# A change to a kernel

A Trainium2 kernel in raw Bass. Each change is traced through the code before it is run; then its result is given, and at the end why.

## The inputs

From the reference program:

~~~python
kernel_name = 'mk_cond_resid_d4_seqx_r8_0f8b9c'
~~~

The reference program's inputs, by name, type and shape:

~~~text
x: float32 [8, 128, 512]
itok_B_0_23: int32 [8]
itok_B_0_15: int32 [8]
itok_B_3_7: int32 [8]
itok_Bx16_0_63: int32 [8, 16]
itok_B_207_1644: int32 [8]
L0_cond_W: float32 [512, 512]
L0_cond_b: float32 [512]
L0_cond_lora_As: float32 [32, 512, 16]
L0_cond_lora_Bs: float32 [32, 16, 512]
L1_cond_weight: float32 [16, 512, 512]
L2_cond_A: float32 [8, 512, 16]
L2_cond_B: float32 [8, 16, 512]
L3_cond_Wq: float32 [4096, 512]
L3_cond_Wk: float32 [1024, 512]
L3_cond_Wv: float32 [1024, 512]
L3_cond_Wo: float32 [512, 4096]
L3_cond_q_norm_w: float32 [128]
L3_cond_k_norm_w: float32 [128]
L3_cond_k_cache: float32 [64, 32, 8, 128]
L3_cond_v_cache: float32 [64, 32, 8, 128]
~~~

## The kernel

This version passes the check below. Parts that the changes do not touch are left out, as marked.

~~~python
from contextlib import ExitStack
import numpy as np
import concourse.bass as bass
from concourse import mybir
ALU = mybir.AluOpType
ACT = mybir.ActivationFunctionType
F32 = mybir.dt.float32
F32R = mybir.dt.float32r
I32 = mybir.dt.int32
P = 128
B = 8
HID = 512
# ... lines 13 to 15 left out
HQ, HK, D = 32, 8, 128
GROUP = HQ // HK
PAGES, PSIZE, NPP = 64, 32, 16
CACHE = NPP * PSIZE
CCH = CACHE // P
CH = CCH + 1
KEYS = CACHE + P
ROWS_PER_PAGE = PSIZE // CCH
UNITS = HK * B
# ... lines 25 to 33 stand in the diff
LORA_SCALE = 2.0
NEG = -1e30
# ... lines 36 to 41 left out
def build(nc, x, x_t, ids0, ids1, ids2, table, lens, w0_t, bias0, lora_a, lora_b, w1_t, w2_b, w2_a,
          w_qkvo, q_norm, k_norm, k_rows, v_rows, inv_freq, row_in_table, ident_in, out):
    ctx = ExitStack()
    with ctx:
        def sem(name):
            return ctx.enter_context(nc.semaphore(name))
        def sb(name, shape, dt=F32, scope=ctx):
            return scope.enter_context(nc.sbuf_tensor(name, shape, dt))
        def pb(name, shape, scope=ctx):
# ... lines 51 to 60 left out
        pos = sb("pos", [P, CACHE])
        len_f = sb("len_f", [P, B])
        row_id = sb("row_id", [P, UNITS], I32)
        neg_half = sb("neg_half", [P, GROUP + 1])
        x_s = sb("x_s", [P, 2, HID], F32R)
        k_raw = sb("k_raw", [P, CCH * D])
# ... lines 67 to 73 stand in the diff
        w_rounded = sem("w_rounded")
        x_s_in, k_in, v_in = sem("x_s_in"), sem("k_in"), sem("v_in")
# ... lines 76 to 83 left out
        def weight_low(chunk, raw):
            hi = w_hi_flat[:, bass.ds(w_home(chunk), WCH)]
            lo = w_lo_flat[:, bass.ds(w_home(chunk), WCH)]
            return nc.gpsimd.tensor_tensor(lo, raw, hi.bitcast(F32), ALU.subtract)
        with ExitStack() as p1:
# ... lines 89 to 137 left out
            def psem(name):
                return ctx.enter_context(nc.semaphore(name))
            w0_in = [psem(f"w0_in_{k}") for k in range(KT)]
            ids_in, other_ids_in, bias_in, ident_in_place = (psem(s) for s in ("ids_in", "other_ids_in", "bias_in", "ident_in_place"))
            x_in, xt_in, ab0_in, w1_in, ab2_in = (
                [psem(f"{name}_{which}") for which in ("even", "odd")] for name in ("x_in", "xt_in", "ab0_in", "w1_in", "ab2_in"))
            ones_set = psem("ones_set")
            w0_hi_out, w0_lo_out = psem("w0_hi_out"), psem("w0_lo_out")
            xt_hi_out, xt_lo_out = psem("xt_hi_out"), psem("xt_lo_out")
            base_done, h0_done, h0_out, l0_done, x1_out = (psem(s) for s in ("base_done", "h0_done", "h0_out", "l0_done", "x1_out"))
            t1_done, t1_out, l1_done, x2_out = (psem(s) for s in ("t1_done", "t1_out", "l1_done", "x2_out"))
            t2_done, t2_out, h2_done, h2_out = (psem(s) for s in ("t2_done", "t2_out", "h2_done", "h2_out"))
            l2_done, x3_out, y_out, t3_done = (psem(s) for s in ("l2_done", "x3_out", "y_out", "t3_done"))
            t3_hi, t3_lo, xt_stored = (psem(s) for s in ("t3_hi", "t3_lo", "xt_stored"))
            tab8_set, pool_step, arg_set, trig_done, tables_set = (
                psem(s) for s in ("tab8_set", "pool_step", "arg_set", "trig_done", "tables_set"))
            w_first_in = [psem(f"w_first_in_{which}") for which in ("even", "odd")]
            def one(t, at):
                return t[bass.ds(at, 1)].rearrange("a p k r -> p (a k) r") if len(t.shape) == 4 else t[bass.ds(at, 1)].rearrange("a p c -> (a p) c")
        with ExitStack() as p2:
            mask = sb("mask", [P, KEYS], scope=p2)
            rot_a = sb("rot_a", [P, GROUP + 1, D], scope=p2)
            rot_b = sb("rot_b", [P, GROUP + 1, D], scope=p2)
            rot = sb("rot", [P, GROUP + 1, D], scope=p2)
            key_sum = sb("key_sum", [P, D], scope=p2)
            junk = sb("junk", [P, GROUP + 1, D], scope=p2)
            sq = sb("sq", [P, GROUP + 1], scope=p2)
# ... lines 165 to 184 stand in the diff
            ps_q = pb("ps_q", [P, 512], p2)
            ps_kv = pb("ps_kv", [P, 512], p2)
            ps_o1 = pb("ps_o1", [P, 512], p2)
            ps_o = (ps_o0, ps_o1)
            def psem(name):
                return ctx.enter_context(nc.semaphore(name))
            mask_set = psem("mask_set")
            q_proj, kv_proj = psem("q_proj"), psem("kv_proj")
            sq_done, var_done, rstd_done, gain_done = (psem(s) for s in ("sq_done", "var_done", "rstd_done", "gain_done"))
            key_rotated = psem("key_rotated")
            q_rotated, q_summed, key_summed, key_scaled, rot_turned = (
                psem(s) for s in ("q_rotated", "q_summed", "key_summed", "key_scaled", "rot_turned"))
            qt_hi_out, qt_lo_out = psem("qt_hi_out"), psem("qt_lo_out")
# ... lines 198 to 204 stand in the diff
            MIDDLE = KEYS - (512 - P)
            CUTS = ((KEYS - MIDDLE, KEYS), (0, KEYS - MIDDLE)), ((0, MIDDLE), (MIDDLE, KEYS))
# ... lines 207 to 222 stand in the diff
                @block.sync
                def _(sp):
# ... lines 225 to 282 left out
                    def next_input(u):
                        sp.wait_ge(kv_proj, u)
                        sp.nop(nofuse=True)
                        sp.dma_start(x_s[:, :, :].bitcast(F32), xt_dram[bass.ds(u & 7, 1), :, :, :].rearrange("a p s c -> p (a s) c")).then_inc(x_s_in, 16)
                    def next_weights(n):
# ... lines 288 to 307 stand in the diff
                    def store_out(u):
                        sp.wait_ge(y_added, u + 1)
# ... lines 310 to 321 stand in the diff
                    next_input(1)
                    next_weights(0)
                    sp.wait_ge(xt_stored, 16 * B)
                    step(0, True, True, False, first=True)
                    with sp.Fori(1, UNITS - AHEAD - 1) as n:
# ... lines 327 to 336 stand in the diff
                @block.gpsimd
                def _(pool):
                    steps = [0]
                    def step(ins):
                        steps[0] += 1
                        ins.then_inc(pool_step, 1)
                        pool.wait_ge(pool_step, steps[0])
# ... lines 344 to 375 left out
                    for row, row_set, raw, rows, arrived in ((k_row, k_row_set, k_raw, k_rows, k_in), (v_row, v_row_set, v_raw, v_rows, v_in)):
                        nc.gpsimd.tensor_copy(row[:, :], row_id[:, 0:1]).then_inc(row_set, 1)
                        pool.wait_ge(row_set, 1)
                        nc.gpsimd.indirect_dma_start(
                            raw[:, :], None, rows, bass.IndirectOffsetOnAxis(row[:, 0:1], axis=0)).then_inc(arrived, 16)
                    def load_chunk(j, at):
                        pool.dma_start(w_raw[:, at, :], one(w_qkvo, 2 * j + at)).then_inc(w_first_in[at], 16)
                    def split_chunk(j, at):
                        c = 2 * j + at
                        pool.wait_ge(w_first_in[at], 16 * (j + 1))
                        pool.nop(nofuse=True)
                        weight_high(nc.gpsimd.tensor_copy, c, w_raw[:, at, :]).then_inc(w_rounded, 1)
                        pool.wait_ge(w_rounded, c + 1)
# ... lines 389 to 405 stand in the diff
                        nc.gpsimd.tensor_copy(row[:, :], row_id[:, bass.ds(u, 1)]).then_inc(row_set, 1)
                        pool.wait_ge(row_set, u + 1)
                        pool.nop(nofuse=True)
                        nc.gpsimd.indirect_dma_start(
                            raw[:, :], None, rows, bass.IndirectOffsetOnAxis(row[:, 0:1], axis=0)).then_inc(arrived, 16)
                    def next_keys(u):
                        pool.wait_ge(kc_turned, u)
                        gather(u, k_row, k_row_set, k_raw, k_rows, k_in)
# ... lines 414 to 424 stand in the diff
                    def move_new_value(u, values):
                        pool.wait_ge(vn_out, u + 1)
                        if values:
# ... lines 428 to 434 stand in the diff
                                next_values(n - 1)
# ... lines 436 to 457 stand in the diff
                def _(act):
                    def copy(dst, src):
                        return nc.scalar.activation(dst, src, ACT.Copy)
                    act.dma_start(ids[:, 0, :], ids0).then_inc(ids_in, 16)
                    def input_high(i, s, first=False):
# ... lines 463 to 465 left out
                        copy(xbt_hi[:, :], xbt[:, slot(s), :]).then_inc(xt_hi_out, 1)
# ... lines 467 to 471 left out
                    def first_turned(e, first=False):
# ... lines 473 to 475 left out
                        copy(x1t[:, :], ps_t1[:, :]).then_inc(t1_out, 1)
                    def second_turned(e, first=False):
# ... lines 478 to 480 left out
                        copy(x2t[:, :], ps_t2[:, :]).then_inc(t2_out, 1)
                    def second_low_rank(e, first=False):
# ... lines 483 to 485 left out
                        copy(h2[:, :], ps_h2[0:RANK, 0:P]).then_inc(h2_out, 1)
                    def third_turned(e, first=False):
# ... lines 488 to 490 left out
                        copy(x3t[:, 0, :], ps_t3[:, :]).then_inc(t3_hi, 1)
# ... lines 492 to 511 left out
                    for k in range(KT):
                        act.wait_ge(w0_in[k], 16)
                        copy(w0_hi[:, k, :], w0_raw[:, k, :]).then_inc(w0_hi_out, 1)
# ... lines 515 to 527 left out
                    def copy(dst, src):
                        return nc.scalar.activation(dst, src, ACT.Copy)
                    def square(src, h):
                        nc.scalar.activation(junk[:, h, :], src, ACT.Square, accum_out=sq[:, h:h + 1]).then_inc(sq_done, 1)
                    def query_squares(u, heads, first=False):
                        act.wait_ge(q_rotated, u + 1)
                        if not first:
                            act.wait_ge(var_done, u)
                        for h in heads:
                            square(ps_q[:, h * D:(h + 1) * D], h)
                    def key_squares(u):
                        act.wait_ge(kv_proj, u + 1)
                        square(ps_kv[:, 0:D], GROUP)
                    def scale_key(u):
                        act.wait_ge(key_summed, u + 1)
                        act.wait_ge(rstd_done, u + 1)
                        nc.scalar.activation(rot[:, GROUP, :], key_sum[:, :], ACT.Copy, scale=rstd[:, GROUP:GROUP + 1]).then_inc(key_scaled, 1)
                    def cached_high(u, first=False):
                        act.wait_ge(kc_turned, u + 1)
# ... lines 547 to 556 stand in the diff
                            act.wait_ge(out_proj, u)
# ... lines 558 to 564 stand in the diff
                        nc.scalar.activation(prob[:, h, :], prob[:, h, :], ACT.Exp, bias=low[:, h:h + 1], scale=-1.0,
                                             accum_out=total[:, h:h + 1]).then_inc(exp_done, 1)
# ... lines 567 to 579 stand in the diff
                            place_rest(n - 1, first=not head)
                        exps(n, 0)
# ... lines 582 to 600 stand in the diff
                    second_turned(B - 1)
                    query_squares(0, range(GROUP), first=True)
                    key_squares(0)
                    new_value(0, first=True)
# ... lines 605 to 621 stand in the diff
                def _(pe):
                    def turn(dst, src, done):
                        for k in range(KT):
                            mm = nc.tensor.transpose(dst[:, k * P:(k + 1) * P], src[:, k * P:(k + 1) * P], ident[:, :])
                        mm.then_inc(done, 1)
                    def three(dst, lhs, rhs, first, final):
# ... lines 628 to 706 left out
                    def weight_rows(unit, at, size):
                        home = ((unit >> 3) & 1) * WCOLS + at
                        return w_hi_flat[:, bass.ds(home, size)], w_lo_flat[:, bass.ds(home, size)]
                    def project(dst, u, at, size, products=range(3 * KT)):
                        for i in products:
                            k = i // 3
                            w, w_rest = weight_rows(u, k * WQKV + at, size)
# ... lines 714 to 728 stand in the diff
                        for c in range(CCH):
                            mm = nc.tensor.transpose(ps_x[:, c * P:(c + 1) * P], k_raw[:, c * D:(c + 1) * D], ident[:, :])
                        mm.then_inc(kc_turned, 1)
                    def turn_rotated(u):
                        pe.wait_ge(q_summed, u + 1)
                        pe.wait_ge(key_scaled, u + 1)
                        for h in range(GROUP):
                            nc.tensor.transpose(ps_q[:, h * P:(h + 1) * P], rot[:, h, :], ident[:, :])
                        nc.tensor.transpose(ps_kv[:, 2 * D:3 * D], rot[:, GROUP, :], ident[:, :]).then_inc(rot_turned, 1)
                    def score_pair(n, pair):
                        pe.wait_ge(low_done, GROUP * n + 2 * pair)
                        heads = 2 * pair, 2 * pair + 1
                        def part(h, piece):
                            lo, hi = CUTS[h % 2][piece]
                            q = qt_hi[:, h * P:(h + 1) * P], qt_lo[:, h * P:(h + 1) * P]
                            return three(ps_s[:, score_slot(h) + lo:score_slot(h) + hi], q,
                                         (keys_of(kt_hi, n, lo, hi), keys_of(kt_lo, n, lo, hi)), True, True)
                        for h in heads:
                            part(h, 0)
                        for h in heads:
                            part(h, 1).then_inc(scores, 1)
                    def values(u, first=False):
                        pe.wait_ge(v_in, 16 * (u + 1))
                        pe.wait_ge(vn_moved, u + 1)
                        pe.wait_ge(pt_in, 16 * NB * (u + 1))
                        if not first:
                            pe.wait_ge(ot_lo_out, 2 * u)
                        for pair in (0, 1):
                            if pair == 1 and not first:
                                pe.wait_ge(y_added, u)
                            for c in range(CH):
                                v = v_raw[:, c * D:(c + 1) * D] if c < CCH else v_new[:, :]
                                mm = nc.tensor.matmul(ps_o[pair][:, 0:PAIR], v, turned_probs(c, pair),
                                                      start=c == 0, stop=c == CH - 1)
                            mm.then_inc(pv_done, 1)
                    def put_out(u):
                        pe.wait_ge(ot_lo_out, 2 * u + 2)
                        for h in range(GROUP):
# ... lines 767 to 786 stand in the diff
                    project_queries(0, first=True)
                    project_new_key(0, first=True)
# ... lines 789 to 793 left out
                    turn_rotated(0)
                    pe.wait_ge(x3_out, B)
                    pe.wait_ge(t3_lo, B - 1)
# ... lines 797 to 805 stand in the diff
                @block.vector
                def _(dve):
                    def rest(dst, src, high):
                        return nc.vector.tensor_tensor(dst, src, high.bitcast(F32), ALU.subtract)
                    def input_low(i, s):
                        dve.wait_ge(xt_hi_out, 2 * i + s + 1)
                        rest(xbt_lo[:, :], xbt[:, slot(s), :], xbt_hi[:, :]).then_inc(xt_lo_out, 1)
                    def third_turned(e):
                        dve.wait_ge(t3_hi, e + 1)
                        rest(x3t[:, 1, :], ps_t3[:, :], x3t[:, 0, :]).then_inc(t3_lo, 1)
# ... lines 816 to 827 left out
                    def keep_sum(e):
                        dve.wait_ge(x3_out, e + 1)
                        nc.vector.tensor_copy(y[:, bass.ds(e, 1), :].rearrange("p a c -> p (a c)"), x3[:, :]).then_inc(y_out, 1)
# ... lines 831 to 856 left out
                    for k in range(KT):
                        dve.wait_ge(w0_hi_out, k + 1)
                        rest(w0_lo[:, k, :], w0_raw[:, k, :], w0_hi[:, k, :]).then_inc(w0_lo_out, 1)
# ... lines 860 to 876 left out
                    def rest(dst, src, high):
                        return nc.vector.tensor_tensor(dst, src, high.bitcast(F32), ALU.subtract)
# ... lines 879 to 886 left out
                    def rotate_queries(u, first=False):
                        dve.wait_ge(q_proj, u + 1)
                        if not first:
                            dve.wait_ge(q_summed, u)
                        q = ps_q[:, :].rearrange("p (h d) -> p h d", h=GROUP)
                        nc.vector.tensor_tensor(rot_a[:, 0:GROUP, :], q, cos_q[:, bass.ds(u & 7, 1), :].broadcast_to([P, GROUP, D]), ALU.mult)
                    def rotate_queries_rest(u):
                        q = ps_q[:, :].rearrange("p (h d) -> p h d", h=GROUP)
                        for here, there, sines in halves(u, sin_q, GROUP):
                            ins = nc.vector.tensor_tensor(rot_b[:, 0:GROUP, here], q[:, :, there], sines, ALU.mult)
                        ins.then_inc(q_rotated, 1)
                    def variances(u, first=False):
                        dve.wait_ge(sq_done, (GROUP + 1) * (u + 1))
                        dve.wait_ge(vn_out, u + 1)
                        if not first:
                            dve.wait_ge(rstd_done, u)
                        nc.vector.tensor_scalar(var[:, :], sq[:, :], 1.0 / D, EPS, ALU.mult, ALU.add).then_inc(var_done, 1)
                    def rotate_key(u, first=False):
                        if not first:
                            dve.wait_ge(key_scaled, u)
                        key = ps_kv[:, 0:D].rearrange("p (h d) -> p h d", h=1)
                        nc.vector.tensor_tensor(rot_a[:, GROUP:, :], key, cos_k[:, bass.ds(u & 7, 1), :], ALU.mult)
                        for here, there, sines in halves(u, sin_k, 1):
                            ins = nc.vector.tensor_tensor(rot_b[:, GROUP:, here], key[:, :, there], sines, ALU.mult)
                        ins.then_inc(key_rotated, 1)
                        dve.wait_ge(key_rotated, u + 1)
                        nc.vector.tensor_tensor(key_sum[:, :], rot_a[:, GROUP, :], rot_b[:, GROUP, :], ALU.add).then_inc(key_summed, 1)
                    def gains(u, first=False):
                        dve.wait_ge(rstd_done, u + 1)
                        nc.vector.tensor_scalar(q_gain[:, :], rstd[:, 0:GROUP], -SCALE, None, ALU.mult).then_inc(gain_done, 1)
                    def weights_high(n):
                        dve.wait_ge(w_raw_in, 16 * (n + 1))
                        weight_high(nc.vector.tensor_copy, n + AHEAD, w_raw[:, 0, :]).then_inc(w_rounded, 1)
# ... lines 920 to 926 stand in the diff
                    def out_low(u, pair):
                        dve.wait_ge(ot_hi_out, 2 * u + pair + 1)
                        half = slice(pair * PAIR, (pair + 1) * PAIR)
                        rest(ot_lo[:, half], ps_o[pair][:, 0:PAIR], ot_hi[:, half]).then_inc(ot_lo_out, 1)
                    def lowest(n, h):
                        dve.wait_ge(scores, GROUP * n + h + 1)
                        dve.nop(nofuse=True)
                        nc.vector.tensor_tensor_reduce(
                            out=prob[:, h, :], in0=ps_s[:, score_slot(h):score_slot(h) + KEYS], in1=mask[:, :], scale=q_gain[:, h:h + 1], scalar=3.0e38,
                            op0=ALU.add, op1=ALU.min, accum_out=low[:, h:h + 1]).then_inc(low_done, 1)
                    def inverse(n, h):
                        dve.wait_ge(exp_done, GROUP * n + h + 1)
                        nc.vector.reciprocal(inv[:, h:h + 1], total[:, h:h + 1]).then_inc(inv_done, 1)
                    def add_out(u):
                        dve.wait_ge(out_proj, u + 1)
                        yb = y[:, bass.ds(u & 7, 1), :].rearrange("p a c -> p (a c)")
                        nc.vector.tensor_tensor(yb, ps_o1[:, :], yb, ALU.add).then_inc(y_added, 1)
                    def turn_blocks(n, h, first=False):
# ... lines 945 to 958 stand in the diff
                        if weights:
# ... lines 960 to 985 stand in the diff
                            dve.wait_ge(low_done, GROUP * (n + 1))
                            set_mask(n + 1)
                    dve.wait_ge(tables_set, 1)
                    rotate_queries(0, first=True)
                    rotate_queries_rest(0)
                    rotary_tables(wk_row, wk_signed, cos_k, sin_k)
                    variances(0, first=True)
                    dve.wait_ge(tables_set, 2)
                    rotate_key(0, first=True)
                    dve.wait_ge(x2_out, B)
# ... lines 996 to 1014 stand in the diff
                    out_low(UNITS - 1, 1)
                    add_out(UNITS - 1)
# ... lines 1017 to 1074 left out
~~~

## The check

Each version is built for the chip and then run in the instruction-level simulator with its race detector on. The run must end, and the outputs must be finite and agree with the reference within bounds. A version can fail by a data race, a semaphore race, a deadlock, NaN or inf, wrong values, a read of memory that it has not written, or a refusal by the build. The simulator fills memory that was never written with NaN and refuses most reads of bytes that still belong to an earlier tile. The race detector takes semaphore waits and drains, with what follows from them, as order. Queue order serves between TensorE's matmuls and transposes, except in the row-tile case below; on another engine it does not order a compute instruction's write after an earlier compute instruction's read, whatever the distance. It also counts as data races, when nothing orders them, two engines on one PSUM bank and 32-partition quadrant, reads included; two matmuls from different row tiles of one tiling mode into one bank and quadrant; and two Pool instructions in which different Q7 cores both read or both write the same 16 partitions, the cores being counted from each operand's start partition. A wait on an engine's compute instruction covers its earlier compute instructions. Most reads of SBUF or PSUM bytes last written under another tensor's name are refused, padding included.

## Change 1, to the kernel above

~~~diff
--- before.py
+++ after.py
@@ -25,9 +25,11 @@
 WQKV = GROUP * D + 2 * D
 WCOLS = KT * WQKV + GROUP * HID
 WCH = WCOLS // B
-AHEAD = B + 1
+AHEAD = B + 2
 BLOCK = 32
 NB = P // BLOCK
+PLANES = GROUP + 1
+ROT_PLANE = 2
 THETA = 10000.0
 EPS = 1e-06
 SCALE = 1.0 / float(np.sqrt(D))
@@ -67,7 +69,7 @@
         v_raw = sb("v_raw", [P, CCH * D])
         k_row = sb("k_row", [P, 1], I32)
         v_row = sb("v_row", [P, 1], I32)
-        blocks_dram = nc.dram_tensor("blocks_placed", [2 * NB, BLOCK, NB, CH * 2 * BLOCK], F32).ap()
+        blocks_dram = nc.dram_tensor("blocks_placed", [PLANES * NB, BLOCK, NB, CH * BLOCK], F32).ap()
         xt_dram = nc.dram_tensor("xt_split", [B, P, 2, HID], F32).ap()
         w_raw_in = sem("w_raw_in")
         w_split = sem("w_split")
@@ -165,20 +167,20 @@
             var = sb("var", [P, GROUP + 1], scope=p2)
             rstd = sb("rstd", [P, GROUP + 1], scope=p2)
             q_gain = sb("q_gain", [P, GROUP], scope=p2)
+            low = sb("low", [P, GROUP], scope=p2)
+            total = sb("total", [P, GROUP], scope=p2)
+            inv = sb("inv", [P, GROUP], scope=p2)
             kt_hi = sb("kt_hi", [P, 2 * KEYS], F32R, scope=p2)
             kt_lo = sb("kt_lo", [P, 2 * KEYS], F32R, scope=p2)
             qt_hi = sb("qt_hi", [P, GROUP * P], F32R, scope=p2)
             qt_lo = sb("qt_lo", [P, GROUP * P], F32R, scope=p2)
-            v_next = sb("v_next", [P, 2 * D], scope=p2)
+            v_next = sb("v_next", [P, 4 * D], scope=p2)
             v_new = sb("v_new", [P, D], scope=p2)
             prob = sb("prob", [P, GROUP, KEYS], scope=p2)
-            blocks = sb("blocks", [P, 2, NB, CH, 2, BLOCK], scope=p2)
-            prob_t = sb("prob_t", [P, NB * CH * GROUP * BLOCK], scope=p2)
+            blocks = sb("blocks", [P, PLANES, NB, CH, BLOCK], scope=p2)
+            prob_t = sb("prob_t", [P, PLANES * NB * CH * BLOCK], scope=p2)
             ot_hi = sb("ot_hi", [P, GROUP * P], F32R, scope=p2)
             ot_lo = sb("ot_lo", [P, GROUP * P], F32R, scope=p2)
-            low = sb("low", [P, GROUP], scope=p2)
-            total = sb("total", [P, GROUP], scope=p2)
-            inv = sb("inv", [P, GROUP], scope=p2)
             ps_s = pb("ps_s", [P, 3 * 512], p2)
             ps_x = pb("ps_x", [P, 512], p2)
             ps_o0 = pb("ps_o0", [P, 512], p2)
@@ -198,7 +200,7 @@
             kc_turned, kc_hi_out, kc_lo_out = psem("kc_turned"), psem("kc_hi_out"), psem("kc_lo_out")
             vn_out, vn_moved = psem("vn_out"), psem("vn_moved")
             scores, low_done, exp_done, inv_done, prob_done = (psem(s) for s in ("scores", "low_done", "exp_done", "inv_done", "prob_done"))
-            blocks_turned = psem("blocks_turned")
+            blocks_turned, rot_blocked = psem("blocks_turned"), psem("rot_blocked")
             blocks_out, pt_in = psem("blocks_out"), psem("pt_in")
             pv_done, ot_hi_out, ot_lo_out = psem("pv_done"), psem("ot_hi_out"), psem("ot_lo_out")
             out_proj, y_added, out_in = psem("out_proj"), psem("y_added"), psem("out_in")
@@ -207,16 +209,25 @@
             def keys_of(kt, u, lo, hi):
                 return kt[:, bass.ds((u & 1) * KEYS + lo, hi - lo)]
             PAIR = 2 * P
+            def plane(h):
+                return h if h < ROT_PLANE else h + 1
+            placed = prob_t[:, :].rearrange("p (h a c q) -> p h a c q", h=PLANES, a=NB, c=CH)
             def turned_probs(c, pair):
-                return prob_t[:, :].rearrange("p (t a c h q) -> p t h a c q", t=2, a=NB, c=CH, h=2)[:, pair, :, :, c, :]
-            def send_blocks(issuer, pair):
-                issuer.dma_start(blocks_dram[pair * NB:(pair + 1) * NB, :, :, :].rearrange("a i j r -> (a i) (j r)"),
-                                 blocks[:, pair, :, :, :, :].rearrange("p j c h q -> p (j c h q)")).then_inc(blocks_out, 16)
+                return placed[:, plane(2 * pair):plane(2 * pair) + 2, :, c, :]
+            placed_queries = placed[:, ROT_PLANE, :, 0:GROUP, :].rearrange("p a c q -> p c a q")
+            placed_key = placed[:, ROT_PLANE, :, GROUP, :]
+            def as_blocks(queries):
+                return queries.rearrange("p (c a q) -> p c a q", c=GROUP, a=NB)
+            def as_key_blocks(key):
+                return key.rearrange("p (a q) -> p a q", a=NB)
+            def send_blocks(issuer, lo, hi):
+                issuer.dma_start(blocks_dram[lo * NB:hi * NB, :, :, :].rearrange("(h a) i j r -> (a i) h (j r)", h=hi - lo),
+                                 blocks[:, lo:hi, :, :, :].rearrange("p h j c q -> p h (j c q)")).then_inc(blocks_out, 16)
             def place_rows(issuer, j):
-                issuer.dma_start(prob_t[j * BLOCK:(j + 1) * BLOCK, :].rearrange("p (a r) -> p a r", a=2 * NB),
+                issuer.dma_start(prob_t[j * BLOCK:(j + 1) * BLOCK, :].rearrange("p (a r) -> p a r", a=PLANES * NB),
                                  blocks_dram[:, :, j, :].rearrange("a i r -> i a r")).then_inc(pt_in, 16)
             def next_value(u):
-                return v_next[:, bass.ds((u & 1) * D, D)]
+                return v_next[:, bass.ds((u & 3) * D, D)]
             def score_slot(h):
                 return P + (h % 2) * KEYS
             with nc.Block() as block:
@@ -288,20 +299,25 @@
                         sp.wait_ge(w_split, n + AHEAD)
                         sp.nop(nofuse=True)
                         sp.dma_start(w_raw[:, 0, :], w_qkvo[bass.ds(n + AHEAD, 1), :, :].rearrange("a p c -> p (a c)")).then_inc(w_raw_in, 16)
-                    def place_blocks(n, first=False):
+                    def place_blocks(n, ahead=True, first=False):
                         sp.wait_ge(blocks_turned, GROUP * n + 2)
                         sp.nop(nofuse=True)
+                        if ahead:
+                            sp.wait_ge(rot_blocked, n + 1)
+                            sp.nop(nofuse=True)
                         if not first:
                             sp.wait_ge(pt_in, 16 * NB * n)
                             sp.nop(nofuse=True)
-                        send_blocks(sp, 0)
+                        send_blocks(sp, 0, ROT_PLANE + 1)
                         sp.wait_ge(blocks_turned, GROUP * (n + 1))
                         sp.nop(nofuse=True)
-                        send_blocks(sp, 1)
+                        send_blocks(sp, ROT_PLANE + 1, PLANES)
                         sp.wait_ge(blocks_out, 32 * (n + 1))
                         sp.nop(nofuse=True)
                         if not first:
                             sp.wait_ge(pv_done, 2 * n)
+                            sp.nop(nofuse=True)
+                            sp.wait_ge(qt_lo_out, n + 2 if ahead else UNITS)
                             sp.nop(nofuse=True)
                         for j in range(NB // 2):
                             place_rows(sp, j)
@@ -310,12 +326,16 @@
                         sp.nop(nofuse=True)
                         sp.dma_start(out[bass.ds(u & 7, 1), :, :].rearrange("a p c -> p (a c)"),
                                      y[:, bass.ds(u & 7, 1), :].rearrange("p a c -> p (a c)")).then_inc(out_in, 16)
-                    def step(n, inputs, weights, finished, first=False):
+                    def step(n, inputs, weights, finished, ahead=True, first=False):
+                        if first:
+                            next_input(n + 2)
+                        if weights and first:
+                            next_weights(n + 1)
                         if inputs:
-                            next_input(n + 2)
-                        if weights:
+                            next_input(n + 3)
+                        if weights and not first:
                             next_weights(n + 1)
-                        place_blocks(n, first)
+                        place_blocks(n, ahead, first)
                         if finished:
                             store_out(n - 2)
                     sp.wait_ge(xt_stored, 32)
@@ -327,10 +347,11 @@
                         step(n, True, True, False)
                     with sp.Fori(UNITS - AHEAD - 1, UNITS - B + 2) as n:
                         step(n, True, False, False)
-                    with sp.Fori(UNITS - B + 2, UNITS - 2) as n:
+                    with sp.Fori(UNITS - B + 2, UNITS - 3) as n:
                         step(n, True, False, True)
-                    step(UNITS - 2, False, False, True)
-                    step(UNITS - 1, False, False, True)
+                    step(UNITS - 3, False, False, True)
+                    step(UNITS - 2, False, False, True, ahead=False)
+                    step(UNITS - 1, False, False, True, ahead=False)
                     store_out(UNITS - 2)
                     store_out(UNITS - 1)
                     sp.wait_ge(out_in, 16 * B)
@@ -389,17 +410,14 @@
                         weight_low(c, w_raw[:, at, :]).then_inc(w_split, 1)
                     load_chunk(0, 0)
                     load_chunk(0, 1)
-                    with pool.Fori(0, (AHEAD - 1) // 2 - 1) as j:
+                    with pool.Fori(0, AHEAD // 2 - 1) as j:
                         for at in (0, 1):
                             split_chunk(j, at)
                             pool.wait_ge(w_split, 2 * j + at + 1)
                             pool.nop(nofuse=True)
                             load_chunk(j + 1, at)
                     split_chunk(AHEAD // 2 - 1, 0)
-                    pool.wait_ge(w_split, AHEAD - 2)
-                    load_chunk(AHEAD // 2, 0)
                     split_chunk(AHEAD // 2 - 1, 1)
-                    split_chunk(AHEAD // 2, 0)
                     def gather(u, row, row_set, raw, rows, arrived):
                         pool.wait_ge(arrived, 16 * u)
                         pool.nop(nofuse=True)
@@ -414,11 +432,18 @@
                     def next_values(u):
                         pool.wait_ge(pv_done, 2 * u)
                         gather(u, v_row, v_row_set, v_raw, v_rows, v_in)
-                    def sum_queries(u, first=False):
+                    def sum_queries(u, turned=None):
                         pool.wait_ge(q_rotated, u + 1)
-                        if not first:
-                            pool.wait_ge(rot_turned, u)
+                        if turned is not None:
+                            pool.wait_ge(rot_turned, turned)
                         nc.gpsimd.tensor_tensor(rot[:, 0:GROUP, :], rot_a[:, 0:GROUP, :], rot_b[:, 0:GROUP, :], ALU.add).then_inc(q_summed, 1)
+                    def rotated_low(u):
+                        def rest(dst, src, high):
+                            return nc.gpsimd.tensor_tensor(dst, src, high.bitcast(F32), ALU.subtract)
+                        pool.wait_ge(qt_hi_out, u + 1)
+                        rest(as_blocks(qt_lo[:, :]), placed_queries, as_blocks(qt_hi[:, :]))
+                        rest(as_key_blocks(keys_of(kt_lo, u, CACHE, KEYS)), placed_key,
+                             as_key_blocks(keys_of(kt_hi, u, CACHE, KEYS))).then_inc(qt_lo_out, 1)
                     def norm_factors(u):
                         pool.wait_ge(var_done, u + 1)
                         nc.gpsimd.tensor_tensor(rstd[:, :], var[:, :], neg_half[:, :], ALU.pow).then_inc(rstd_done, 1)
@@ -428,7 +453,7 @@
                             pool.wait_ge(pv_done, 2 * u)
                         pool.nop(nofuse=True)
                         nc.gpsimd.tensor_copy(v_new[:, :], next_value(u)).then_inc(vn_moved, 1)
-                    def step(n, weights, keys, last, first=False, second=False):
+                    def step(n, weights, keys, ahead, first=False, second=False, last=False):
                         if not first:
                             move_new_value(n - 1, not second)
                             if not second:
@@ -436,22 +461,28 @@
                         if weights:
                             pool.wait_ge(w_rounded, n + AHEAD + 1)
                             weight_low(n + AHEAD, w_raw[:, 0, :]).then_inc(w_split, 1)
-                        if not last:
-                            sum_queries(n + 1)
-                            norm_factors(n + 1)
-                        if keys:
+                        if first:
+                            sum_queries(1, turned=1)
+                            norm_factors(1)
+                            next_keys(2)
+                        if ahead:
+                            sum_queries(n + 2, turned=2 if first else None)
+                            norm_factors(n + 2)
+                        if keys and not first:
                             next_keys(n + 2)
-                    sum_queries(0, first=True)
+                        if not first and not last:
+                            rotated_low(n + 1)
+                    sum_queries(0)
                     norm_factors(0)
                     next_keys(1)
-                    step(0, True, True, False, first=True)
-                    step(1, True, True, False, second=True)
+                    step(0, True, True, True, first=True)
+                    step(1, True, True, True, second=True)
                     with pool.Fori(2, UNITS - AHEAD) as n:
-                        step(n, True, True, False)
+                        step(n, True, True, True)
                     with pool.Fori(UNITS - AHEAD, UNITS - 2) as n:
-                        step(n, False, True, False)
+                        step(n, False, True, True)
                     step(UNITS - 2, False, False, False)
-                    step(UNITS - 1, False, False, True)
+                    step(UNITS - 1, False, False, False, last=True)
                     move_new_value(UNITS - 1, True)
                     next_values(UNITS - 1)
                 @block.scalar
@@ -547,10 +578,15 @@
                         if not first:
                             act.wait_ge(scores, GROUP * (u - 1))
                         copy(keys_of(kt_hi, u, 0, CACHE), ps_x[:, :]).then_inc(kc_hi_out, 1)
-                    def rotated_high(u):
+                    def first_rotated_high(u):
                         act.wait_ge(rot_turned, u + 1)
                         copy(qt_hi[:, :], ps_q[:, :])
                         copy(keys_of(kt_hi, u, CACHE, KEYS), ps_kv[:, 2 * D:3 * D]).then_inc(qt_hi_out, 1)
+                    def rotated_high(u):
+                        act.wait_ge(pt_in, 16 * NB * (u - 1))
+                        act.wait_ge(scores, GROUP * u)
+                        copy(as_blocks(qt_hi[:, :]), placed_queries)
+                        copy(as_key_blocks(keys_of(kt_hi, u, CACHE, KEYS)), placed_key).then_inc(qt_hi_out, 1)
                     def out_high(u, pair, first=False):
                         act.wait_ge(pv_done, 2 * u + pair + 1)
                         if not first:
@@ -558,7 +594,7 @@
                         copy(ot_hi[:, pair * PAIR:(pair + 1) * PAIR], ps_o[pair][:, 0:PAIR]).then_inc(ot_hi_out, 1)
                     def new_value(u, first=False):
                         if not first:
-                            act.wait_ge(vn_moved, u - 1)
+                            act.wait_ge(vn_moved, u - 3)
                         copy(next_value(u), ps_kv[:, D:2 * D]).then_inc(vn_out, 1)
                     def exps(n, h):
                         act.wait_ge(low_done, GROUP * n + h + 1)
@@ -567,13 +603,18 @@
                     def normalize(n, h):
                         act.wait_ge(inv_done, GROUP * n + h + 1)
                         nc.scalar.activation(prob[:, h, :], prob[:, h, :], ACT.Copy, scale=inv[:, h:h + 1]).then_inc(prob_done, 1)
-                    def place_rest(n, first=False):
+                    def place_rest(n, ahead=True, first=False):
                         act.wait_ge(blocks_out, 32 * (n + 1))
                         if not first:
                             act.wait_ge(pv_done, 2 * n)
+                            act.wait_ge(qt_lo_out, n + 2 if ahead else UNITS)
                         for j in range(NB // 2, NB):
                             place_rows(act, j)
-                    def step(n, last, head=True, out=True, first=False):
+                    def query_norms(u, first=False):
+                        query_squares(u, range(GROUP))
+                        key_squares(u)
+                        new_value(u, first=first)
+                    def step(n, last, head=True, out=True, first=False, second=False, ahead=True):
                         if head:
                             out_high(n - 2, 1, first=first)
                         if out:
@@ -582,19 +623,27 @@
                         exps(n, 1)
                         normalize(n, 0)
                         normalize(n, 1)
-                        if not last:
-                            query_squares(n + 1, range(GROUP))
-                            key_squares(n + 1)
-                            new_value(n + 1, first=not out)
+                        if not out:
+                            query_norms(n + 1, first=True)
+                        elif ahead:
+                            query_norms(n + 2, first=not head)
                         exps(n, 2)
                         exps(n, 3)
-                        if not last:
+                        if not out:
                             scale_key(n + 1)
+                        elif ahead:
+                            scale_key(n + 2)
                         normalize(n, 2)
                         normalize(n, 3)
                         if not last:
                             cached_high(n + 1, first=not out)
-                            rotated_high(n + 1)
+                            if out:
+                                rotated_high(n + 1)
+                            else:
+                                first_rotated_high(n + 1)
+                        if not out:
+                            query_norms(n + 2, first=True)
+                            scale_key(n + 2)
                         if out:
                             out_high(n - 1, 0, first=not head)
                     store(B - 2)
@@ -605,17 +654,18 @@
                     second_low_rank(B - 1)
                     cached_high(0, first=True)
                     scale_key(0)
-                    rotated_high(0)
+                    first_rotated_high(0)
                     third_turned(B - 1)
                     store(B - 1)
                     step(0, False, head=False, out=False)
                     step(1, False, head=False)
                     step(2, False, first=True)
-                    with act.Fori(3, UNITS - 1) as n:
+                    with act.Fori(3, UNITS - 2) as n:
                         step(n, False)
-                    step(UNITS - 1, True)
+                    step(UNITS - 2, False, ahead=False)
+                    step(UNITS - 1, True, ahead=False)
                     out_high(UNITS - 2, 1)
-                    place_rest(UNITS - 1)
+                    place_rest(UNITS - 1, ahead=False)
                     out_high(UNITS - 1, 0)
                     out_high(UNITS - 1, 1)
                 @block.tensor
@@ -714,15 +764,19 @@
                             mm = nc.tensor.matmul(dst, x_s[:, int(i % 3 == 2), k * P:(k + 1) * P], w_rest if i % 3 == 1 else w,
                                                   start=i == 0, stop=i == 3 * KT - 1)
                         return mm
-                    def project_queries(u, first=False):
+                    def project_queries(u, first=False, turned=False):
                         pe.wait_ge(x_s_in, 16 * (u + 1))
                         if not first:
                             pe.wait_ge(w_split, ((u >> 3) << 3) + B)
+                            pe.wait_ge(q_rotated, u)
+                            pe.wait_ge(sq_done, (GROUP + 1) * u)
+                        if turned:
                             pe.wait_ge(qt_lo_out, u)
                         project(ps_q[:, :], u, 0, GROUP * D).then_inc(q_proj, 1)
                     def project_new_key(u, first=False):
                         if not first:
                             pe.wait_ge(vn_out, u)
+                            pe.wait_ge(key_rotated, u)
                         project(ps_kv[:, 0:2 * D], u, GROUP * D, 2 * D).then_inc(kv_proj, 1)
                     def turn_cached(u):
                         pe.wait_ge(k_in, 16 * (u + 1))
@@ -767,20 +821,27 @@
                             ot = ot_hi[:, h * P:(h + 1) * P], ot_lo[:, h * P:(h + 1) * P]
                             mm = three(ps_o1[:, :], ot, weight_rows(u, KT * WQKV + h * HID, HID), h == 0, h == GROUP - 1)
                         mm.then_inc(out_proj, 1)
-                    def step(n, last, out=True, pv=True):
+                    def step(n, last, out=True, pv=True, ahead=True):
                         pe.wait_ge(qt_lo_out, n + 1)
                         pe.wait_ge(kc_lo_out, n + 1)
                         score_pair(n, 0)
+                        if not pv:
+                            project_queries(n + 1, turned=True)
+                        elif ahead:
+                            project_queries(n + 2)
+                        score_pair(n, 1)
+                        if not pv:
+                            project_new_key(n + 1)
+                        elif ahead:
+                            project_new_key(n + 2)
                         if not last:
-                            project_queries(n + 1)
-                        score_pair(n, 1)
-                        if not last:
-                            project_new_key(n + 1)
                             turn_cached(n + 1)
                         if out:
                             put_out(n - 2)
-                        if not last:
+                        if not pv:
                             turn_rotated(n + 1)
+                            project_queries(n + 2, turned=True)
+                            project_new_key(n + 2)
                         if pv:
                             values(n - 1, first=not out)
                     pe.wait_ge(w_split, B)
@@ -797,9 +858,10 @@
                     turn(ps_t3, x3, t3_done)
                     step(0, False, out=False, pv=False)
                     step(1, False, out=False)
-                    with pe.Fori(2, UNITS - 1) as n:
+                    with pe.Fori(2, UNITS - 2) as n:
                         step(n, False)
-                    step(UNITS - 1, True)
+                    step(UNITS - 2, False, ahead=False)
+                    step(UNITS - 1, True, ahead=False)
                     put_out(UNITS - 2)
                     values(UNITS - 1)
                     put_out(UNITS - 1)
@@ -920,7 +982,7 @@
                     def cached_low(u):
                         dve.wait_ge(kc_hi_out, u + 1)
                         rest(keys_of(kt_lo, u, 0, CACHE), ps_x[:, :], keys_of(kt_hi, u, 0, CACHE)).then_inc(kc_lo_out, 1)
-                    def rotated_low(u):
+                    def first_rotated_low(u):
                         dve.wait_ge(qt_hi_out, u + 1)
                         rest(qt_lo[:, :], ps_q[:, :], qt_hi[:, :])
                         rest(keys_of(kt_lo, u, CACHE, KEYS), ps_kv[:, 2 * D:3 * D], keys_of(kt_hi, u, CACHE, KEYS)).then_inc(qt_lo_out, 1)
@@ -945,14 +1007,19 @@
                         dve.wait_ge(prob_done, GROUP * n + h + 1)
                         if h == 0 and not first:
                             dve.wait_ge(blocks_out, 32 * n)
-                        nc.vector.transpose(blocks[:, h // 2, :, :, h % 2, :].rearrange("p j c q -> p c j q"),
+                        nc.vector.transpose(blocks[:, plane(h), :, :, :].rearrange("p j c q -> p c j q"),
                                             prob[:, h, :].rearrange("p (c j k) -> p c j k", c=CH, j=NB)).then_inc(blocks_turned, 1)
-                    def step(n, weights, last, head=True, out=True, first=False):
+                    def turn_rotated(u):
+                        dve.wait_ge(q_summed, u + 1)
+                        dve.wait_ge(key_scaled, u + 1)
+                        nc.vector.transpose(blocks[:, ROT_PLANE, :, :, :].rearrange("p j c q -> p c j q"),
+                                            rot[:, :, :].rearrange("p c (j k) -> p c j k", j=NB)).then_inc(rot_blocked, 1)
+                    def step(n, weights, last, head=True, out=True, ahead=True):
                         if head:
                             out_low(n - 2, 1)
                         dve.wait_ge(mask_set, n + 1)
                         dve.wait_ge(gain_done, n + 1)
-                        if not first:
+                        if out:
                             dve.wait_ge(blocks_turned, GROUP * n)
                         lowest(n, 0)
                         lowest(n, 1)
@@ -960,26 +1027,38 @@
                             weights_high(n)
                         inverse(n, 0)
                         inverse(n, 1)
-                        if not last:
-                            rotate_queries(n + 1)
-                            rotate_queries_rest(n + 1)
+                        u = n + 2 if out else n + 1
+                        if ahead:
+                            rotate_queries(u)
+                            rotate_queries_rest(u)
                         lowest(n, 2)
                         lowest(n, 3)
-                        turn_blocks(n, 0, first)
-                        if not last:
-                            variances(n + 1)
-                            rotate_key(n + 1)
+                        turn_blocks(n, 0, not out)
+                        if out and not last:
+                            dve.wait_ge(low_done, GROUP * (n + 1))
+                            gains(n + 1)
+                        if ahead:
+                            variances(u)
+                            rotate_key(u)
                         turn_blocks(n, 1)
                         inverse(n, 2)
                         inverse(n, 3)
+                        if out and ahead:
+                            turn_rotated(u)
                         if head:
                             add_out(n - 2)
                         turn_blocks(n, 2)
                         turn_blocks(n, 3)
                         if not last:
                             cached_low(n + 1)
-                            rotated_low(n + 1)
-                            gains(n + 1)
+                            if not out:
+                                first_rotated_low(n + 1)
+                                gains(n + 1)
+                                rotate_queries(n + 2)
+                                rotate_queries_rest(n + 2)
+                                variances(n + 2)
+                                rotate_key(n + 2)
+                                turn_rotated(n + 2)
                         if out:
                             out_low(n - 1, 0)
                         if not last:
@@ -996,19 +1075,20 @@
                     third_sum(B - 1, slot(B - 1))
                     gains(0)
                     cached_low(0)
-                    rotated_low(0)
+                    first_rotated_low(0)
                     keep_sum(B - 1)
                     third_turned(B - 1)
                     dve.wait_ge(y_out, B)
                     nc.vector.memset(mask[:, CACHE:], 0.0)
                     set_mask(0)
-                    step(0, True, False, head=False, out=False, first=True)
+                    step(0, True, False, head=False, out=False)
                     step(1, True, False, head=False)
                     with dve.Fori(2, UNITS - AHEAD) as n:
                         step(n, True, False)
-                    with dve.Fori(UNITS - AHEAD, UNITS - 1) as n:
+                    with dve.Fori(UNITS - AHEAD, UNITS - 2) as n:
                         step(n, False, False)
-                    step(UNITS - 1, False, True)
+                    step(UNITS - 2, False, False, ahead=False)
+                    step(UNITS - 1, False, True, ahead=False)
                     out_low(UNITS - 2, 1)
                     add_out(UNITS - 2)
                     out_low(UNITS - 1, 0)
~~~

### Trace

1. The diff, hunk by hunk.
- Constants: AHEAD 9→10, PLANES=5, ROT_PLANE=2.
- blocks_dram, blocks, prob_t gain a fifth plane holding rotated queries and key; v_next goes from 2 to 4 slots; low/total/inv only move.
- Semaphore rot_blocked is new.
- Helpers: plane, placed, placed_queries, placed_key, as_blocks, send_blocks(lo,hi).
- SP: waits rot_blocked and qt_lo_out; inputs run one unit further ahead.
- Pool: w_first loop is 2 chunks shorter per tail; sum_queries(n+2); rotated_low moves to Pool.
- ACT: rotated_high reads prob_t; squares, new_value and scale_key run for n+2.
- PE: projections run for n+2; turn_rotated only for units 0 and 1.
- DVE: turn_rotated as a 32×32 transpose; rotate, variances and key for n+2; gains moves earlier.

2. Space. Per partition blocks is 5·4·5·32·4 = 12800 B against 2·4·5·2·32·4 = 10240; prob_t grows likewise by 2560; v_next by 1024. Growth is about 6 KiB; the total cannot be formed from the printed lines.

3. Layout. DVE writes blocks[p, 2, j, c, q] from rot[p, c, (j k)]; CH = 5 = PLANES = GROUP+1, so c = head or key. Each 32×32 block transposes: block row group a, column group j. Then place_rows puts dram rows (h a), i, j, r at partition 32j+i, giving placed[p=d, h, a, c, q] = rot[32a+q, c, d]. placed_queries "p a c q -> p c a q" is therefore qT[d, c, token]. This matches the PE transpose it replaces.
turned_probs for pair 1 takes planes plane(2)=3 and 4; pair 0 takes 0 and 1. Order is h, a, q: 256 columns. Consistent.

4. send_blocks dims: `(h a) i j r -> (a i) h (j r)`: h has stride NB·rows, (a i) merges, j r merges. Legal. Counts: two sends of 16 give blocks_out 32 per n; unchanged.

5. Weight pipeline: before, AHEAD=9 chunks split; j loop ran 0..2, then chunks 6, 7, 8. Now the loop range(0,4) splits chunks 0..7 and loads j+1 up to 4, i.e. chunks 8, 9; then split_chunk(4,0) and (4,1). Total 10. w_split 10. SP next_weights(n) waits n+10; w_raw_in count n+1; DVE weights_high(n) handles chunk n+10. DVE and Pool use UNITS-AHEAD = 54 with UNITS 64: steps 0..53 handle chunks 10..63. SP: next_weights(0), step 0 → 1, the Fori to UNITS-AHEAD-1 = 53 covers n=1..52 → n+1 up to 53. Complete. In step 0 `weights and first` next_weights(1) waits w_split 11, met by Pool step 0 after w_rounded 11 from DVE step 0.
Is the w_hi home overwritten too early? The ring holds 2·WCOLS, 16 chunks: chunk n+10 overwrites chunk n-6, of weight set (n-6)>>3. Unit u uses set u>>3. At n=6, chunk 16 overwrites set 0 chunk 0, set 0 being used by units 0..7. That would hurt if chunk c were simply an eighth of the columns at home c mod 16. Before, at AHEAD 9, chunk 16 came at n=7 while unit 7 still projected at n=6 (n+1), and its put_out(7) ran at n=9.

6. That question is worked in columns. KT=4, WQKV=768, so WCOLS=4·768+4·512=5120 and WCH=640. Chunk 0 covers columns 0..639, the k=0 q and k columns; the put_out columns start at 3072, chunk 4.8. Old: weights_high(7) on DVE at step 7 follows lowest(7,0), which waits scores 29; unit 7's projection came in PE step 6, before. New: weights_high(6) at step 6 follows lowest(6,1), scores 26; unit 7 is projected in PE step 5, before. Safe. Chunk 20 (columns 2560..3199) overwrites chunk 4 at n=10, whose columns 3072.. belong to put_out(7) with h=0. put_out(7) runs in PE step 9, before the scores of step 10. DVE waits scores ≥ 42, which covers earlier PE work. Safe; for AHEAD 11 it would not have been.
Arrival: unit 8 needs w_split ≥ 16 at PE step 6, in project_queries(8) after score_pair(6,0). Chunk 15 is n=5. Met. Unit u=8's wait is ((8>>3)<<3)+8=16, covering chunks 8..15. For put_out the same set is in place.

7. SP inputs: first: next_input(2), next_weights(1), next_input(3). next_input(u) waits kv_proj ≥ u. next_input(2) needs kv_proj 2: PE step 0 project_new_key(1). next_input(3) needs kv_proj 3: project_new_key(2) at the end of PE step 0, after turn_rotated(1), which needs q_summed 2 and key_scaled 2. SP place_blocks(0) comes only later. Does anything in PE step 0 need SP's place? The qt_lo_out wait `turned` in project_queries(2) is ≥ 2, from first_rotated_low(1) on DVE in step 0, which needs qt_hi_out 2 from ACT. ACT normalizes head 3, then cached_high(1), first_rotated_high(1). DVE turn_blocks need only prob_done. No placement. Fine.
Last: n=UNITS-4=60 gives next_input(63); the Fori ends at 61; step(61, False…). Total inputs 64. store_out flags: the first with finished is n=58 → unit 56, onwards to 63. Fine.

8. Pool step 0: next_keys(2) waits kc_turned 2, PE turn_cached(1). Then sum_queries(2, turned=2) waits q_rotated 3 and rot_turned 2. norm_factors(2) waits var_done 3. DVE variances(2) waits sq_done 15 and vn_out 3: ACT query_norms(2, first). Fine. ACT's query_squares(2) waits var_done 2. rstd in norm_factors(2) overwrites rstd[1] readers: gains(1) and scale_key(1). var_done(3) on DVE follows gains(1) in order, but a wait on var_done covers DVE's earlier ones. scale_key(1) on ACT: sq_done 15 is covered through var_done 3. Fine.
For n≥1: norm_factors(n+2) overwrites rstd read by gains(n+1), placed before variances(n+2): ordered. DVE gains(n+1) waits rstd_done n+2. q_gain readers, lowest(n,3), finish by low_done 4(n+1). Good.

9. Rot hazard: sum_queries(n+2) writes rot queries, read by DVE turn_rotated(n+1). Pool waits q_rotated n+3, which DVE issues in step n after turn_rotated(n+1) of step n-1; covers it. ACT scale_key(n+2) writes rot[GROUP], read by the same transpose: waits key_summed n+3, DVE again later. For unit 2, scale_key(2) against PE turn_rotated(1): ACT waited rot_turned 2. Closed.
key_sum overwritten by rotate_key(u): waits key_scaled u. rot_a queries: waits q_summed u. rot_b in rotate_queries_rest is written after the same wait.

10. blocks plane 2: turn_rotated(n+2) in DVE step n writes after turn_blocks(n,0), which waited blocks_out 32n, so send(n-1) is complete. For step 0's turn_rotated(2) nothing earlier is sent; SP place_blocks(0) waits rot_blocked 1. Step 1: turn_rotated(3) after blocks_out 32. rot_blocked n+1 on SP n: unit n+2. Good; last ahead is n=61, unit 63.

11. prob_t plane 2: placed in step n with unit n+2; read by rotated_high(n+2) and rotated_low(n+2), awaited at placement n+1 by qt_lo_out ≥ n+3; the line says n+2 for placement n, the same. rotated_high(u) waits pt_in 64(u-1): placement u-2 complete. The ahead=False value is UNITS for n=62 (unit 63, qt_lo_out 64), and n=63. Good.
Does Pool reach rotated_low(n+1) in time? Pool step n runs move_new_value(n-1), next_values(n-2 or n-1), sums, next_keys(n+2) on kc_turned n+2, then rotated_low(n+1). Values(n-1) on PE waits pt_in 64n and vn_moved n. Placement n-1 needs qt_lo_out n+1 = unit n: Pool step n-1. No cycle. next_keys(n+2): PE turn_cached(n+1), step n. ACT rotated_high(n+1) waits scores 4(n+1), pt_in 64n. Place_rest(n-1) on ACT occurs at step n start. Fine.

12. Pool's two rest instructions: reads by partitions 0..127 from start 0, same core mapping. kt_lo write parity: readers score(n-1) complete? qt_hi_out n+2 follows scores 4(n+1). qt_lo likewise. Pool reads prob_t written by DMA: known through ACT's wait.

13. PE ps_q: project_queries(n+2) waits q_rotated n+2 and sq_done 5(n+2). Units before are read by rotates and squares only. ps_kv: vn_out, key_rotated; key squares precede vn_out. For n=0 unit 2, qt_lo_out 2 covers first_rotated readers of ps_q, ps_kv. At step 1, project_queries(3) waits sq_done 15. Does rotate_queries(DVE) collide with ACT squares on one bank? query_squares waits q_rotated; the next rotate_queries waits q_proj. For ps_kv: rotate_key waits via variances on vn_out. key_squares waits kv_proj. Closed.

14. v_next with 4 slots: new_value(u) waits vn_moved u-3, slot u&3 last held u-4. At u=2 with first=True, u=3 with first at n=1. At n=2, u=4: vn_moved 1, Pool step 1. Closed. ACT key_squares' sq overwrites wait var_done u.

15. Deadlock check, steady step n: ACT query_norms(n+2) waits q_rotated n+3 (DVE after inverse(n,1)), q_proj from PE after score_pair(n,0). key_squares needs kv_proj n+3, after score_pair(n,1), which waits low_done 4n+2: DVE lowest 0, 1. DVE rotate_queries(n+2) waits q_proj n+3, q_summed n+2, fine. PE project_queries(n+2) needs x_s_in n+3: SP next_input(n+2) issued in step n-1, waiting kv_proj n+2, PE step n-1. SP step n-1 opens with it, after place_blocks(n-2), which waits qt_lo_out n and pv_done 2(n-2). Fine. variances waits vn_out n+3; turn_blocks(n,0) needs prob_done 4n+1, ACT normalize first. DVE gains waits rstd_done n+2, Pool step n-1. DVE turn_rotated(n+2) waits key_scaled n+3: ACT after exps(n,3), itself needing low_done of lowest 3; rstd_done n+3 from Pool after move_new_value(n-1): pv_done 2(n-1), vn_out n, and next_values(n-2): pv_done 2(n-2). PE values(n-2) is step n-1. No cycle.
ACT cached_high(n+1) waits kc_turned n+2, then rotated_high waits scores, met.

16. The riskiest new access is Pool's read of prob_t plane 2 and its overwrite by the next placement; `sp.wait_ge(qt_lo_out, n + 2 if ahead else UNITS)` and the matching ACT line close it. The weight ring at AHEAD 10 also clears. The forecast is a pass, with residual doubt about the unseen space total and unprinted lines.

Verdict before the run: it passes the check (chance of passing: 77 in 100).

### Result

The version passed the check.

## Why change 1 passed

A near version failed with a data race:

~~~text
RaceCondition: Single-core race (core 0)
WRITE(q_gain) without proper synchronization with prior op READ(q_gain) which is DVE instruction #127, but this WRITE is only synchronized with DVE instructions through #120.
[cut]
~~~

From that version to this one:

~~~diff
--- before.py
+++ after.py
@@ -1034,7 +1034,8 @@
                         lowest(n, 2)
                         lowest(n, 3)
+                        turn_blocks(n, 0, not out)
                         if out and not last:
+                            dve.wait_ge(low_done, GROUP * (n + 1))
                             gains(n + 1)
-                        turn_blocks(n, 0, not out)
                         if ahead:
                             variances(u)
~~~

Moving `gains(n + 1)` up is where the change could most easily break. `gains` writes `q_gain`, and `lowest(n, 2)` and `lowest(n, 3)`, issued just before it in step n, read it as `scale=q_gain[:, h:h + 1]`. Both sit on DVE. By the check's stated rule, queue order there does not order a write after an earlier read.

The printed line `dve.wait_ge(low_done, GROUP * (n + 1))` closes this: each `lowest` increments `low_done`, so the wait covers all four reads.

The near version had neither that wait nor `turn_blocks(n, 0, not out)` before `gains`. Its message reports a write of `q_gain` synchronized only through #120 while a read is #127. #127 is likely `lowest(n, 2)` or `lowest(n, 3)`; the message does not name it.

Moving `turn_blocks` alone would not suffice (not run): its wait `prob_done` 4n+1 follows ACT's `exps(n, 1)`, hence `low_done` 4n+2, which covers heads 0 and 1 only.

In the kernel before the change, `gains(n+1)` came after `turn_blocks(n, 3)`, whose `prob_done` 4n+4 already implied all four reads. Step 0 keeps that order. The rule comes from the check and the message; the chip's behaviour was not run.

The trace in hindsight. Step 8 decided it: "q_gain readers, lowest(n,3), finish by low_done 4(n+1)" names the guarding value, though not the line. Four slips and one loose step change nothing.

Step 1, "2 chunks shorter per tail": the tail goes from three chunks to two, and the loop gains a trip.

Step 5, "That would hurt if chunk c were simply an eighth of the columns at home c mod 16": step 6 takes just that layout and finds it safe.

Step 6, "follows lowest(7,0), which waits scores 29", is true but loose: `weights_high` also follows `lowest(7, 1)`, scores 30.

Steps 11 and 15, "next_values(n-2 or n-1)" and "next_values(n-2): pv_done 2(n-2)": the call is `next_values(n - 1)`, pv_done 2(n-1), still met by PE step n-1.

Step 6 rests on the unprinted `w_home` and `KT`. The pass settles the unseen space total of step 2 and the simulated order and deadlock doubts.

To carry over. When a VectorE write of a small per-unit operand is moved up towards its readers on the same engine, check that a semaphore wait covers the last of those reads, since a wait reaching only the earlier heads leaves the race this checker reported.
